# A change to a kernel

A Trainium2 kernel in raw Bass. Each change is traced through the code before it is run; then its result is given, and at the end why.

## The inputs

From the reference program:

~~~python
kernel_name = 'mk_rec_standalone_d1_rec_6c5955'
_drawn_inputs = setup_inputs
def setup_inputs(seed: int = 0):
    np.random.seed(seed)
    _w = jnp.asarray
    def _rec_inputs():
        import jax
        import jax.numpy as jnp
        _rk = jax.random.key(seed)
        r_x = -0.000611745 + 1.00059 * jax.random.normal(jax.random.fold_in(_rk, 1), (1024, 39, 16), jnp.float32)
        return r_x
    r_x = _rec_inputs()
    def _L0_rec_setup():
        import jax, jax.numpy as jnp
        import numpy as np
        F0 = 39
        CIN_SIZES = [128, 128, 128]
        B, D = (4096, 16)
        def _cin_forward(x, weights, biases):
            x0 = x
            xk = x
            fields = [F0] + CIN_SIZES
            outs = []
            for idx, s in enumerate(CIN_SIZES):
                fk = fields[idx]
                w = weights[idx].reshape(F0, fk, s)
                out = jnp.einsum('bid,bjd,ijs->bsd', x0, xk, w) + biases[idx][None, :, None]
                outs.append(out)
                xk = out
            res = jnp.concatenate(outs[1:], axis=1)
            return jnp.sum(res, axis=-1)
        key = jax.random.key(seed)
        ks = jax.random.split(key, 7)
        fields = [F0] + CIN_SIZES
        inp = {'x': jax.random.normal(ks[0], (B, F0, D), dtype=jnp.float32)}
        for i, s in enumerate(CIN_SIZES):
            m = fields[i] * F0
            inp[f'w{i}'] = jax.random.normal(ks[1 + 2 * i], (m, s), dtype=jnp.float32) * (2.0 / (m + s)) ** 0.5
            inp[f'b{i}'] = jax.random.normal(ks[2 + 2 * i], (s,), dtype=jnp.float32) * 0.02
        return inp
    _L0_rec_all = _L0_rec_setup()
    _L0_rec_in = {k: v for k, v in _L0_rec_all.items() if k in ('w0', 'b0', 'w1', 'b1', 'w2', 'b2', )}
    del _L0_rec_all
    return {
        "r_x": r_x,
        "L0_rec_w0": _L0_rec_in["w0"],
        "L0_rec_b0": _L0_rec_in["b0"],
        "L0_rec_w1": _L0_rec_in["w1"],
        "L0_rec_b1": _L0_rec_in["b1"],
        "L0_rec_w2": _L0_rec_in["w2"],
        "L0_rec_b2": _L0_rec_in["b2"],
    }
def setup_inputs(seed=0):
    import zlib
    import numpy as np
    out = dict(_drawn_inputs(seed))
    spreads = {}
    factors = {'L0_rec_b0': 3.951}
    for name, (base, spread) in spreads.items():
        noise = np.random.default_rng([zlib.crc32(name.encode()), seed]).standard_normal(out[name].shape)
        drawn = base * np.exp(spread * noise) if base else spread * noise
        out[name] = jnp.asarray(drawn.astype(out[name].dtype))
    for name, factor in factors.items():
        out[name] = (out[name] * factor).astype(out[name].dtype)
    return out
~~~

## The kernel

This version passes the check below.

~~~python
import concourse.bass as bass
from concourse import mybir
from contextlib import ExitStack
B, F, D, S = 1024, 39, 16, 128
N = B * D
CH = 512
NCH = N // CH
HB = 512
REP = 128 // F
R3 = REP * F
SHIFTS = (F + 1) // 2
EXTRA = 128 - R3
NT = SHIFTS // REP
FORMS = NT // 2
NZ = NT + 1
REST = 2 * (F - FORMS * EXTRA)
RH, RL = 32, 64
RK = RL + REST
NB = N // 128
BPC = CH // 128
GB = 128 // D
FX = F + 1
BATCHES = (40, 40, 40, 8)
ENDS = [sum(BATCHES[:k + 1]) for k in range(len(BATCHES))]
YB = max(BATCHES) * GB
W1P = 4
TAIL = BATCHES[-1] * GB
FIRST = ((0, 1), (1, 2), (2, BPC))
STAGES = [(0, 128 * a, 128 * e) for a, e in FIRST] + [(c, 0, CH) for c in range(1, NCH)]
LEAD = len(FIRST) - 1
NQ = -(-F // 4)
ACT_GROUPS = (1, 3, 6, 8)
RING = 6
ZR = 3
POOL_OPS = 6
SLOTS = BPC * NQ
def fields_of(q):
    return range(4 * q, min(4 * q + 4, F))
def act_groups(b):
    return ACT_GROUPS if b < NB - 1 else ACT_GROUPS[:-1]
def dve_fields(b):
    return [i for q in range(NQ) if q not in act_groups(b) for i in fields_of(q)]
ND = len(dve_fields(0))
DVE_PAIRS = {slot: (n - 1) % NZ for n, slot in enumerate((0, 5, 7, 10, 15, 17, 20))}
PE_PAIRS = {slot + 8: t for slot, t in DVE_PAIRS.items() if t < NT}
PE_PAIRS[30] = NT
PE_G = 1
PE_LAYER2 = {14 + n: range(5 * n, min(5 * n + 5, F)) for n in range(8)}
DVE_FIRST = {7: ((1, 0), (1, 1), (1, 2)), 9: ((1, 3), (1, 4), (1, 5), (1, 6))}
PE_FIRST = {8: ((1, 0), (1, 1), (1, 2)), 9: ((1, 3), (1, 4), (1, 5), (1, 6))}
DVE_FIRST.update({11 + t: ((2, t),) for t in range(NZ)})
PE_FIRST.update({12 + t: ((2, t),) for t in range(NZ)})
DVE_FIRST.update({24 + n: ((3, (n - 1) % NZ),) for n in range(NZ)})
PE_FIRST.update({27 + t: ((3, t),) for t in range(NZ)})
ACT_REST = (27, 2)
SPLIT_FIRST = {10: 1, 19: 2}
ACT_O0 = 3 * NQ + 3
DVE_O0 = 3 * NQ + 5
ACT_Y2 = 22
ACT_WEIGHTS = {0: (3, 4, 5), 1: (6,), 3: (7,), 4: (8, 9)}
DVE_WEIGHTS = {2: 6, 5: 8}
ACT_SUM = 5
ACT_COPY = 3
ACT_X = (22, 12)
STARTS = {c * BPC + a // 128: st for st, (c, a, e) in enumerate(STAGES)}
def made(st, t):
    return st * NZ + (t + 1 if st <= LEAD else (t + 1) % NZ + 1)
def used(st, t):
    return st * NZ + t + 1
def batch_of(b):
    k = next(k for k, end in enumerate(ENDS) if b < end)
    return k, b - (ENDS[k] - BATCHES[k])
def w1_part(q):
    return slice(W1P * q, min(W1P * q + W1P, F))
NW = -(-F // W1P)
def macs(g):
    b, q = divmod(g, NQ)
    return b * ND + len([i for i in dve_fields(b) if i < 4 * q + 4])
def taken(g):
    b, q = divmod(g, NQ)
    return b * len(ACT_GROUPS) + len([a for a in act_groups(b) if a <= q])
def ring():
    bank, user, last, turn = [], [], {}, 0
    for g in range(NB * NQ):
        b = g // NQ
        if turn == RING - 1 and any(end <= b < end + 3 for end in ENDS):
            turn = 0
        bank.append(turn)
        user.append(last.get(turn))
        last[turn] = g
        turn = (turn + 1) % RING
    return bank, user
BANK, USER = ring()
LENT = [max(g for g in range(end * NQ) if BANK[g] == RING - 1) for end in ENDS]
def cin_kernel(nc: bass.Bass, xp, xq, xr, xt, w0, b0, w1, b1, w2, b2, out, tail):
    f32, f32r = mybir.dt.float32, mybir.dt.float32r
    ALU, ACT = mybir.AluOpType, mybir.ActivationFunctionType
    ctx = ExitStack()
    with ctx:
        def sb(name, shape, dt=f32):
            return ctx.enter_context(nc.sbuf_tensor(name, shape, dt))
        def sem(name):
            return ctx.enter_context(nc.semaphore(name))
        w1h = sb("w1h", [128, F, S], f32r)
        w1l = sb("w1l", [128, F, S], f32r)
        w2s = sb("w2s", [128, F, S])
        w0s = sb("w0s", [128, NZ, S])
        w0r = sb("w0r", [RK, S], f32r)
        bias = sb("bias", [128, 3])
        b2x = sb("b2x", [128, 1])
        b1row = sb("b1row", [128, S])
        b2row = sb("b2row", [TAIL, S])
        xn = sb("xn", [128, 2, BPC, F])
        xd = sb("xd", [128, 2, 2, BPC, GB, FX], f32r)
        xe = sb("xe", [128, 2, 2, BPC, FX], f32r)
        xa = sb("xa", [128, 2, FORMS, CH])
        xs = sb("xs", [128, NT, CH])
        xb = sb("xb", [RK, 2, CH])
        z = sb("z", [128, ZR, CH])
        zb = sb("zb", [RK, CH])
        zr = sb("zr", [RK, CH], f32r)
        o0h = sb("o0h", [128, 2, CH], f32r)
        o0l = sb("o0l", [128, 2, CH], f32r)
        tm = sb("tm", [128, len(ACT_GROUPS), HB])
        su = sb("su", [128, HB])
        hs = sb("hs", [128, 2, S])
        acc = sb("acc", [128, 2, 2, S])
        o1t = sb("o1t", [128, S])
        o1h = sb("o1h", [128, S], f32r)
        o1l = sb("o1l", [128, S], f32r)
        gs = sb("gs", [128, FX, YB])
        y2 = sb("y2", [128, YB])
        y2t = sb("y2t", [TAIL, S])
        w1raw = gs[:, 0:F, 0:S]
        xb0 = gs[0:REST, 0:2 * BPC, YB - S:YB].rearrange("p (a k) s -> p a k s", a=2)
        w0b = tm[:, 0:2, :].rearrange("p a b -> p (a b)")[:, 0:NZ * S].rearrange("p (t s) -> p t s", t=NZ)
        p_p = [ctx.enter_context(nc.psum_tensor(f"p{k}", [128, HB], f32)) for k in range(RING)]
        g_p = ctx.enter_context(nc.psum_tensor("g_p", [128, HB], f32))
        o0_p = ctx.enter_context(nc.psum_tensor("o0_p", [128, CH], f32))
        y2_p = p_p[RING - 1]
        w1_in = [sem(f"w1_in{q}") for q in range(NW)]
        w2_in, w0_in, bias_in, b1_in, b2_in = sem("w2_in"), sem("w0_in"), sem("bias_in"), sem("b1_in"), sem("b2_in")
        tail_ready, last_ready = sem("tail_ready"), sem("last_ready")
        xn_in = [sem(f"xn_in{k}") for k in range(2)]
        xa_in = [sem(f"xa_in{k}") for k in range(2)]
        first_in = [sem(f"first_in{k}") for k in range(LEAD + 1)]
        xd_in = [sem(f"xd_in{k}") for k in range(2)]
        xs_in, xb_in = [sem(f"xs_in{t}") for t in range(NT)], sem("xb_in")
        w0h_ready, w0r_ready = sem("w0h_ready"), sem("w0r_ready")
        zh_ready, zr_ready = sem("zh_ready"), sem("zr_ready")
        xd_set, xh_ready, xl_ready = sem("xd_set"), sem("xh_ready"), sem("xl_ready")
        o1h_ready, o1l_ready = sem("o1h_ready"), sem("o1l_ready")
        w0_ready, w1h_ready, b2_ready = sem("w0_ready"), sem("w1h_ready"), sem("b2_ready")
        w1l_ready = [sem(f"w1l_ready{q}") for q in range(NW)]
        z_ready, z_used = sem("z_ready"), sem("z_used")
        o0h_ready, o0l_ready = sem("o0h_ready"), sem("o0l_ready")
        p_ready, mac_done, t_ready, pool_done = sem("p_ready"), sem("mac_done"), sem("t_ready"), sem("pool_done")
        g_summed, g_ready = sem("g_summed"), sem("g_ready")
        y2_summed, y2_ready = sem("y2_summed"), sem("y2_ready")
        y1_stored, y2_stored = sem("y1_stored"), sem("y2_stored")
        def low_weights(eng, q):
            eng.wait_ge(w1h_ready, q + 1)
            at = w1_part(q)
            eng.tensor_tensor(w1l[:, at, :], w1raw[:, at, :], w1h[:, at, :].bitcast(f32), ALU.subtract)\
               .then_inc(w1l_ready[q], 1)
        block = ctx.enter_context(nc.Block())
        @block.sync
        def _(sp):
            def load_pairs(st):
                c, a, e = STAGES[st]
                cols = slice(c * CH + a, c * CH + e)
                if c >= 2:
                    sp.wait_ge(z_ready, (st - 1) * NZ)
                if c == 0:
                    sp.dma_start(xa[:, 0, :, a:e], xq[:, :, cols]).then_inc(first_in[st], 16)
                    sp.dma_start(xs[:, :, a:e], xp[:, :, cols]).then_inc(first_in[st], 16)
                    for k in range(2):
                        sp.dma_start(xb0[:, k, a // S:e // S, :],
                                     xr[0:REST, k, cols].rearrange("p (k s) -> p k s", s=S)).then_inc(first_in[st], 16)
                    return
                if c >= 2:
                    sp.wait_ge(z_ready, made(st - 1, NT))
                sp.dma_start(xb[:, :, :], xr[:, :, cols]).then_inc(xb_in, 16)
                sp.dma_start(xa[:, c % 2, :, :], xq[:, :, cols]).then_inc(xa_in[c % 2], 16)
                for t in range(NT):
                    sp.wait_ge(z_ready, made(st - 1, t))
                    sp.dma_start(xs[:, t, :], xp[:, t, cols]).then_inc(xs_in[t], 16)
            def load_rows(c):
                if c >= 2:
                    sp.wait_ge(mac_done, macs((c - 1) * BPC * NQ - 1))
                    sp.wait_ge(t_ready, taken((c - 1) * BPC * NQ - 1))
                    sp.wait_ge(xl_ready, c - 1)
                sp.dma_start(xn[:, c % 2, :, :], xt[:, c * BPC:(c + 1) * BPC, :]).then_inc(xn_in[c % 2], 16)
            def load_diagonal(c):
                if c == 0:
                    sp.wait_ge(xd_set, 3)
                if c >= 2:
                    sp.wait_ge(g_summed, (c - 1) * BPC)
                sp.wait_ge(xl_ready, c + 1)
                for b in range(GB):
                    sp.dma_start(xd[D * b:D * b + D, c % 2, :, :, b, :].bitcast(f32),
                                 xe[D * b:D * b + D, c % 2, :, :, :].bitcast(f32)).then_inc(xd_in[c % 2], 16)
            def store_y1(k):
                at, n = (ENDS[k] - BATCHES[k]) * GB, BATCHES[k] * GB
                sp.wait_ge(g_ready, ENDS[k])
                sp.dma_start(out[0:S, at:at + n], gs[:, F, 0:n]).then_inc(y1_stored, 16)
            def store_y2(k):
                at, n = (ENDS[k] - BATCHES[k]) * GB, BATCHES[k] * GB
                sp.wait_ge(y2_ready, k + 1)
                sp.dma_start(out[S:2 * S, at:at + n], y2[:, 0:n]).then_inc(y2_stored, 16)
            load_pairs(0)
            for q in range(NW):
                at = w1_part(q)
                sp.dma_start(w1raw[:, at, :], w1[:, at, :]).then_inc(w1_in[q], 16)
            load_pairs(1)
            load_pairs(2)
            sp.dma_start(b2row[:, :], b2.rearrange("(a s) -> a s", a=1).broadcast_to([TAIL, S])).then_inc(b2_in, 16)
            load_rows(1)
            load_diagonal(0)
            load_pairs(LEAD + 1)
            load_pairs(LEAD + 2)
            load_diagonal(1)
            for c in range(2, NCH):
                load_rows(c)
                if (c - 1) * BPC in ENDS:
                    store_y1(ENDS.index((c - 1) * BPC))
                if c + 1 < NCH:
                    load_pairs(LEAD + c + 1)
                load_diagonal(c)
                if c == 4:
                    sp.dma_start(w2s[:, :, :], w2[:, :, :]).then_inc(w2_in, 16)
                for k, end in enumerate(ENDS):
                    if c - 2 == end // BPC:
                        store_y2(k)
            store_y2(len(ENDS) - 2)
            store_y1(len(ENDS) - 1)
            sp.wait_ge(tail_ready, 1)
            sp.dma_start(tail[:, :], y2t[:, :]).then_inc(y2_stored, 16)
            sp.wait_ge(y1_stored, len(ENDS) * 16)
            sp.wait_ge(y2_stored, len(ENDS) * 16)
        @block.gpsimd
        def _(pool):
            pool.memset(xe[:, :, 0, :, F:FX].bitcast(f32), 1.0).then_inc(xd_set, 1)
            pool.memset(xe[:, :, 1, :, F:FX].bitcast(f32), 0.0).then_inc(xd_set, 1)
            pool.memset(xd[:, :, :, :, :, :].bitcast(f32), 0.0).then_inc(xd_set, 1)
            for q in range(1, NW, 2):
                low_weights(pool, q)
            def low_rest(c, sums):
                pool.wait_ge(zh_ready, c)
                pool.wait_ge(pool_done, sums)
                pool.tensor_tensor(zr[RL:RK, :], zb[RL:RK, :], zr[RL:RK, :].bitcast(f32), ALU.subtract)\
                    .then_inc(zr_ready, 1)
                pool.wait_ge(zr_ready, c)
            def low_sum(b):
                pool.wait_ge(o1h_ready, b + 1)
                pool.wait_ge(pool_done, (b + 1) * POOL_OPS + 1)
                if b:
                    pool.wait_ge(g_summed, b)
                pool.tensor_tensor(o1l[:, :], o1t[:, :], o1h[:, :].bitcast(f32), ALU.subtract).then_inc(o1l_ready, 1)
                pool.wait_ge(o1l_ready, b + 1)
            def low_x(c, sums):
                pool.wait_ge(xh_ready, c + 1)
                pool.wait_ge(pool_done, sums)
                pool.tensor_tensor(xe[:, c % 2, 1, :, 0:F], xn[:, c % 2, :, :],
                                   xe[:, c % 2, 0, :, 0:F].bitcast(f32), ALU.subtract).then_inc(xl_ready, 1)
                pool.wait_ge(xl_ready, c + 1)
            for b in range(NB):
                n = b * POOL_OPS
                pool.wait_ge(t_ready, 4 * b + 2)
                pool.tensor_tensor(su[:, :], tm[:, 0, :], tm[:, 1, :], ALU.add).then_inc(pool_done, 1)
                if b:
                    low_sum(b - 1)
                if b == 0 or b == 3:
                    low_x(b // 3, n + 1)
                elif b % BPC == 1 and 0 < b // BPC < NCH - 1:
                    low_x(b // BPC + 1, n + 1)
                if b % BPC == 0 and 0 < b // BPC < NCH - 1:
                    low_rest(b // BPC + 1, n + 1)
                for k in range(2, len(act_groups(b))):
                    pool.wait_ge(t_ready, 4 * b + k + 1)
                    pool.wait_ge(pool_done, n + k - 1)
                    pool.tensor_tensor(su[:, :], su[:, :], tm[:, k, :], ALU.add).then_inc(pool_done, 1)
                if b == 2:
                    low_rest(1, n + 3)
                n += len(act_groups(b)) - 4
                pool.wait_ge(pool_done, n + 3)
                pool.tensor_tensor(hs[:, :, :].rearrange("p a s -> p (a s)"), su[:, 0:2 * S], su[:, 2 * S:4 * S],
                                   ALU.add).then_inc(pool_done, 1)
                if b == NB - 1:
                    break
                pool.wait_ge(pool_done, n + 4)
                pool.wait_ge(mac_done, (b + 1) * ND)
                pool.tensor_tensor(hs[:, :, :], hs[:, :, :], acc[:, b % 2, :, :], ALU.add).then_inc(pool_done, 1)
                pool.wait_ge(pool_done, n + 5)
                pool.tensor_tensor(o1t[:, :], hs[:, 0, :], hs[:, 1, :], ALU.add).then_inc(pool_done, 1)
        @block.scalar
        def _(act):
            for k, dst in enumerate((w0s, w0b)):
                act.dma_start(dst[:, 0:NZ, :], w0[k]).then_inc(w0_in, 16)
            with nc.allow_non_contiguous_dma(reason="short bias columns"):
                for k, b in ((0, b0), (2, b2)):
                    act.dma_start(bias[:, k:k + 1], b.rearrange("(s a) -> s a", a=1)).then_inc(bias_in, 16)
            act.dma_start(xn[:, 0, :, :], xt[:, 0:BPC, :]).then_inc(xn_in[0], 16)
            act.dma_start(b1row[:, :], b1.rearrange("(a s) -> a s", a=1).broadcast_to([128, S])).then_inc(b1_in, 16)
            def high_weights(q):
                act.wait_ge(w1_in[q], 16)
                act.activation(w1h[:, w1_part(q), :], w1raw[:, w1_part(q), :], ACT.Copy).then_inc(w1h_ready, 1)
            def split_o0(st):
                c, a, e = STAGES[st]
                act.wait_ge(z_used, used(st, NT))
                act.activation(o0h[:, c % 2, a:e], o0_p[:, a:e], ACT.Identity, bias=bias[:, 0:1]).then_inc(o0h_ready, 1)
            def high_rest(c):
                st = LEAD + c
                act.wait_ge(z_ready, made(st, NT))
                act.wait_ge(z_used, used(st - 1, NT))
                act.activation(zr[:, :], zb[:, :], ACT.Copy).then_inc(zh_ready, 1)
            def scale_group(b, q):
                g, k = b * NQ + q, ACT_GROUPS.index(q)
                if b:
                    act.wait_ge(pool_done, (b - 1) * POOL_OPS + max(k, 1))
                elif k == 0:
                    act.wait_ge(w0_ready, 3)
                act.wait_ge(p_ready, g + 1)
                for j, i in enumerate(fields_of(q)):
                    mul = act.activation(tm[:, k, S * j:S * j + S], p_p[BANK[g]][:, S * j:S * j + S], ACT.Copy,
                                         scale=xn[:, b // BPC % 2, b % BPC, i:i + 1])
                mul.then_inc(t_ready, 1)
            def high_sum(b):
                act.wait_ge(pool_done, (b + 1) * POOL_OPS)
                if b:
                    act.wait_ge(g_summed, b)
                    act.wait_ge(o1l_ready, b)
                act.activation(o1h[:, :], o1t[:, :], ACT.Copy).then_inc(o1h_ready, 1)
            def high_x(c):
                act.wait_ge(xn_in[c % 2], (c // 2 + 1) * 16)
                if c >= 2:
                    act.wait_ge(xd_in[c % 2], c // 2 * 16 * GB)
                act.activation(xe[:, c % 2, 0, :, 0:F], xn[:, c % 2, :, :], ACT.Copy).then_inc(xh_ready, 1)
            def copy_g(b):
                k, n = batch_of(b)
                if k and n == 0:
                    act.wait_ge(y1_stored, k * 16)
                act.wait_ge(g_summed, b + 1)
                at = n * GB
                act.activation(gs[:, :, at:at + GB], g_p[:, 0:GB * FX].rearrange("p (b f) -> p f b", b=GB),
                               ACT.Copy).then_inc(g_ready, 1)
            def finish_y2(k):
                act.wait_ge(y2_summed, k + 1)
                if k == 0:
                    act.wait_ge(b2_ready, 1)
                else:
                    act.wait_ge(y2_stored, k * 16)
                n = BATCHES[k] * GB
                act.activation(y2[:, 0:n], y2_p[:, 0:n], ACT.Identity, bias=b2x[:, 0:1]).then_inc(y2_ready, 1)
            for q in range(3):
                high_weights(q)
            act.wait_ge(bias_in, 32)
            split_o0(0)
            for c in range(NCH):
                act.wait_ge(xn_in[c % 2], (c // 2 + 1) * 16)
                for slot in range(SLOTS):
                    b, q = c * BPC + slot // NQ, slot % NQ
                    if slot == ACT_Y2 and c * BPC in ENDS:
                        finish_y2(ENDS.index(c * BPC))
                    if c == 0 and slot in SPLIT_FIRST:
                        split_o0(SPLIT_FIRST[slot])
                    if c == 0 and slot in ACT_WEIGHTS:
                        for k in ACT_WEIGHTS[slot]:
                            high_weights(k)
                    if c == 0 and slot == 5:
                        act.wait_ge(w0_ready, 3)
                        act.activation(w0r[:, :], w0s[0:RK, NT, :], ACT.Copy).then_inc(w0h_ready, 1)
                    if slot == ACT_REST[c > 0] and c + 1 < NCH:
                        high_rest(c + 1)
                    if q == ACT_COPY and b >= 2:
                        if b == 2:
                            for k in range(NW):
                                act.wait_ge(w1l_ready[k], 1)
                        copy_g(b - 2)
                    if q == ACT_SUM and b:
                        high_sum(b - 1)
                    if slot == 5 and c == 0:
                        high_x(0)
                    if slot == ACT_X[c > 0] and c + 1 < NCH:
                        high_x(c + 1)
                    if q in act_groups(b):
                        scale_group(b, q)
                    if slot == ACT_O0 and c + 1 < NCH:
                        split_o0(LEAD + c + 1)
            copy_g(NB - 2)
            copy_g(NB - 1)
        @block.vector
        def _(dve):
            def make_pairs(st, t):
                v = st * NT + t
                c, a, e = STAGES[st]
                if c == 0 and t == 0:
                    dve.wait_ge(first_in[st], 64)
                if t == NT:
                    p = RK if c else REST
                    if c:
                        dve.wait_ge(xb_in, 16 * c)
                    if c == 1:
                        dve.wait_ge(z_used, used(LEAD, NT))
                    elif c:
                        dve.wait_ge(zr_ready, c - 1)
                    to, of = zb[0:p, a:e], [xb[0:p, k, a:e] for k in range(2)]
                    if c == 0:
                        to, of = to.rearrange("p (k s) -> p k s", s=S), [xb0[:, k, a // S:e // S, :] for k in range(2)]
                    dve.tensor_tensor(to, of[0], of[1], ALU.mult).then_inc(z_ready, 1)
                    return
                if c:
                    dve.wait_ge(xs_in[t], 16 * c)
                if c and t == 0:
                    dve.wait_ge(xa_in[c % 2], (c + 1) // 2 * 16)
                if v >= ZR:
                    dve.wait_ge(z_used, used(*divmod(v - ZR, NT)))
                dve.tensor_tensor(z[:, v % ZR, 0:e - a], xs[:, t, a:e], xa[:, c % 2, t // 2, a:e], ALU.mult)\
                   .then_inc(z_ready, 1)
            def split_low(st):
                c, a, e = STAGES[st]
                dve.wait_ge(o0h_ready, st + 1)
                dve.scalar_tensor_tensor(out=o0l[:, c % 2, a:e], in0=o0_p[:, a:e], scalar=bias[:, 0:1],
                                         in1=o0h[:, c % 2, a:e].bitcast(f32), op0=ALU.add, op1=ALU.subtract)\
                   .then_inc(o0l_ready, 1)
            def mac_group(b, q):
                g = b * NQ + q
                dve.wait_ge(p_ready, g + 1)
                for j, i in enumerate(fields_of(q)):
                    n = dve_fields(b).index(i)
                    src, dst = p_p[BANK[g]][:, S * j:S * j + S], acc[:, b % 2, n % 2, :]
                    if n == 0 and b >= 2:
                        dve.wait_ge(pool_done, (b - 2) * POOL_OPS + 5)
                    if n == 1:
                        dve.tensor_scalar(dst, src, xn[:, b // BPC % 2, b % BPC, i:i + 1], None, ALU.mult).then_inc(mac_done, 1)
                        continue
                    if n >= 2:
                        dve.wait_ge(mac_done, b * ND + n - 1)
                    dve.scalar_tensor_tensor(out=dst, in0=src, scalar=xn[:, b // BPC % 2, b % BPC, i:i + 1],
                                             in1=dst if n else b1row[:, :], op0=ALU.mult, op1=ALU.add)\
                       .then_inc(mac_done, 1)
            dve.wait_ge(w0_in, 32)
            def pair_weights(a, e):
                dve.tensor_tensor(w0s[:, a:e, :], w0s[:, a:e, :], w0b[:, a:e, :], ALU.add).then_inc(w0_ready, 1)
            pair_weights(0, 2)
            make_pairs(0, 0)
            make_pairs(0, 1)
            pair_weights(2, 4)
            pair_weights(4, NZ)
            for t in range(2, NZ):
                make_pairs(0, t)
            low_weights(dve, 0)
            dve.wait_ge(bias_in, 32)
            split_low(0)
            for q in (2, 4):
                low_weights(dve, q)
            dve.tensor_scalar(b2x[:, :], bias[:, 2:3], float(D), None, ALU.mult).then_inc(b2_ready, 1)
            dve.wait_ge(b1_in, 16)
            for c in range(NCH):
                dve.wait_ge(xn_in[c % 2], (c // 2 + 1) * 16)
                for slot in range(SLOTS):
                    if c == 0:
                        if slot == 13:
                            dve.wait_ge(w0h_ready, 1)
                            dve.tensor_tensor(w0r[RH:RH + REST, :], w0s[RH:RH + REST, NT, :],
                                              w0r[RH:RH + REST, :].bitcast(f32), ALU.subtract).then_inc(w0r_ready, 1)
                        if slot in DVE_WEIGHTS:
                            low_weights(dve, DVE_WEIGHTS[slot])
                        for st, t in DVE_FIRST.get(slot, ()):
                            make_pairs(st, t)
                        if slot in SPLIT_FIRST:
                            split_low(SPLIT_FIRST[slot])
                    elif slot in DVE_PAIRS and c + 1 < NCH:
                        make_pairs(LEAD + c + 1, DVE_PAIRS[slot])
                    if slot == DVE_O0 and c + 1 < NCH:
                        split_low(LEAD + c + 1)
                    b, q = c * BPC + slot // NQ, slot % NQ
                    if q not in act_groups(b):
                        mac_group(b, q)
            dve.wait_ge(pool_done, (NB - 1) * POOL_OPS + 3)
            dve.wait_ge(mac_done, (NB - 1) * ND + len(dve_fields(NB - 1)))
            dve.tensor_tensor(hs[:, :, :], hs[:, :, :], acc[:, (NB - 1) % 2, :, :], ALU.add).then_inc(last_ready, 1)
            dve.wait_ge(last_ready, 1)
            dve.wait_ge(o1l_ready, NB - 1)
            dve.wait_ge(g_summed, NB - 1)
            dve.tensor_tensor(o1h[:, :], hs[:, 0, :], hs[:, 1, :], ALU.add).then_inc(o1h_ready, 1)
            dve.tensor_tensor(o1t[:, :], hs[:, 0, :], hs[:, 1, :], ALU.add).then_inc(last_ready, 1)
            dve.wait_ge(last_ready, 2)
            dve.wait_ge(o1h_ready, NB)
            dve.tensor_tensor(o1l[:, :], o1t[:, :], o1h[:, :].bitcast(f32), ALU.subtract).then_inc(o1l_ready, 1)
            dve.wait_ge(b2_in, 16)
            dve.wait_ge(y2_summed, len(ENDS))
            dve.scalar_tensor_tensor(out=y2t[:, :], in0=b2row[:, :], scalar=float(D), in1=y2_p[0:TAIL, 0:S],
                                     op0=ALU.mult, op1=ALU.add).then_inc(tail_ready, 1)
        @block.tensor
        def _(pe):
            def layer0(st, t):
                v = st * NT + t
                c, a, e = STAGES[st]
                if t == NT and c:
                    pe.wait_ge(zr_ready, c)
                    if c == 1:
                        pe.wait_ge(w0r_ready, 1)
                    pe.matmul(o0_p[:, a:e], w0r[:, :], zr[:, a:e], start=False, stop=True).then_inc(z_used, 1)
                    return
                pe.wait_ge(z_ready, made(st, t))
                if t == 0 and st:
                    pe.wait_ge(o0l_ready, st)
                at, rows = (w0s[:, t, :], z[:, v % ZR, 0:e - a]) if t < NT else (w0s[0:REST, t, :], zb[0:REST, a:e])
                pe.matmul(o0_p[:, a:e], at, rows, start=(t == 0), stop=(t == NT)).then_inc(z_used, 1)
            def consumed(g):
                if g % NQ in act_groups(g // NQ):
                    pe.wait_ge(t_ready, taken(g))
                else:
                    pe.wait_ge(mac_done, macs(g))
            def group(b, q):
                g, c = b * NQ + q, b // BPC
                if b < 1:
                    pe.wait_ge(w1h_ready, fields_of(q)[-1] // W1P + 1)
                    pe.wait_ge(w1l_ready[fields_of(q)[-1] // W1P], 1)
                if q == 0 and b in STARTS:
                    pe.wait_ge(o0h_ready, STARTS[b] + 1)
                    pe.wait_ge(o0l_ready, STARTS[b] + 1)
                if USER[g] is not None:
                    consumed(USER[g])
                    k = len([end for end in ENDS if end <= b])
                    if BANK[g] == RING - 1 and k and USER[g] // NQ < ENDS[k - 1]:
                        pe.wait_ge(y2_ready, k)
                cols = slice(b % BPC * 128, b % BPC * 128 + 128)
                high, low = o0h[:, c % 2, cols], o0l[:, c % 2, cols]
                fs = slice(fields_of(q)[0], fields_of(q)[-1] + 1)
                dst = p_p[BANK[g]][:, 0:S * len(fields_of(q))]
                wh, wl = (w[:, fs, :].rearrange("p i s -> p (i s)") for w in (w1h, w1l))
                pe.matmul(dst, high, wh, start=True, stop=False)
                pe.matmul(dst, high, wl, start=False, stop=False)
                pe.matmul(dst, low, wh, start=False, stop=True).then_inc(p_ready, 1)
            def g_sum(b):
                c, k = b // BPC, b % BPC
                pe.wait_ge(o1l_ready, b + 1)
                if k == 0:
                    pe.wait_ge(xd_in[c % 2], (c // 2 + 1) * 16 * GB)
                if b:
                    pe.wait_ge(g_ready, b)
                xh, xl = (xd[:, c % 2, a, k, :, :].rearrange("p b f -> p (b f)") for a in range(2))
                dst = g_p[:, 0:GB * FX]
                pe.matmul(dst, o1h[:, :], xh, start=True, stop=False)
                pe.matmul(dst, o1h[:, :], xl, start=False, stop=False)
                pe.matmul(dst, o1l[:, :], xh, start=False, stop=True).then_inc(g_summed, 1)
            def layer2(k, fields):
                n = BATCHES[k] * GB
                if fields[0] == 0:
                    pe.wait_ge(g_ready, ENDS[k])
                    consumed(LENT[k])
                    if k == 0:
                        pe.wait_ge(w2_in, 16)
                    else:
                        pe.wait_ge(y2_ready, k)
                for i in fields:
                    mm = pe.matmul(y2_p[:, 0:n], w2s[:, i, :], gs[:, i, 0:n], start=(i == 0), stop=(i == F - 1))
                if fields[-1] == F - 1:
                    mm.then_inc(y2_summed, 1)
            for t in range(NZ):
                pe.wait_ge(w0_ready, 1 if t < 2 else 2 if t < 4 else 3)
                layer0(0, t)
            for c in range(NCH):
                for slot in range(SLOTS):
                    b, q = c * BPC + slot // NQ, slot % NQ
                    if c * BPC in ENDS and slot in PE_LAYER2:
                        layer2(ENDS.index(c * BPC), PE_LAYER2[slot])
                    if c and slot in PE_PAIRS and c + 1 < NCH:
                        layer0(LEAD + c + 1, PE_PAIRS[slot])
                    group(b, q)
                    if c == 0:
                        for st, t in PE_FIRST.get(slot, ()):
                            layer0(st, t)
                    if q == PE_G and b >= 2:
                        g_sum(b - 2)
                    if b == NB - 1 and q == NQ - 1:
                        g_sum(b - 1)
            g_sum(NB - 1)
            pe.wait_ge(g_ready, NB)
            consumed(LENT[-1])
            pe.wait_ge(y2_ready, len(ENDS) - 1)
            for i in range(F):
                mm = pe.matmul(y2_p[0:TAIL, 0:S], gs[:, i, 0:TAIL], w2s[:, i, :], start=(i == 0), stop=(i == F - 1))
            mm.then_inc(y2_summed, 1)
def kernel(**inputs):
    import numpy as np
    import concourse.bacc as bacc
    from concourse.bass_utils import run_bass_kernel_spmd
    x = np.asarray(inputs["r_x"])
    by_field = np.ascontiguousarray(x.transpose(1, 0, 2).reshape(F, N))
    first, second = np.zeros((128, NZ), int), np.zeros((128, NZ), int)
    held = np.ones((128, NZ), bool)
    held[:, NT] = False
    f = np.arange(F)
    for t in range(NT):
        for k in range(REP):
            first[F * k:F * k + F, t], second[F * k:F * k + F, t] = f, (f + REP * t + k) % F
        g = t // 2 * EXTRA + np.arange(EXTRA)
        first[R3:, t], second[R3:, t] = g, (g + REP * NT + t % 2) % F
    g = np.arange(FORMS * EXTRA, F)
    for at in (0, RH, RL):
        first[at:at + REST, NT] = np.concatenate([g, g])
        second[at:at + REST, NT] = np.concatenate([(g + REP * NT) % F, (g + REP * NT + 1) % F])
        held[at:at + REST, NT] = True
    rest = np.zeros((RK, 2, N), np.float32)
    for k, of in enumerate((first, second)):
        rest[held[:RK, NT], k] = by_field[of[:RK, NT][held[:RK, NT]]]
    arrays = {
        "xp": np.ascontiguousarray(by_field[second[:, :NT]]),
        "xq": np.ascontiguousarray(by_field[first[:, 0:NT:2]]),
        "xr": rest,
        "xt": np.ascontiguousarray(x.transpose(0, 2, 1).reshape(NB, 128, F).transpose(1, 0, 2)),
    }
    w = np.asarray(inputs["L0_rec_w0"]).reshape(F, F, S)
    pairs = np.zeros((2, 128, NZ, S), np.float32)
    pairs[0][held] = w[first, second][held]
    apart = held & (first != second)
    pairs[1][apart] = w[second, first][apart]
    arrays["w0"] = pairs
    arrays["b0"] = np.ascontiguousarray(inputs["L0_rec_b0"])
    for k in (1, 2):
        arrays[f"w{k}"] = np.ascontiguousarray(
            np.asarray(inputs[f"L0_rec_w{k}"]).reshape(F, 128, S).transpose(1, 0, 2))
        arrays[f"b{k}"] = np.ascontiguousarray(inputs[f"L0_rec_b{k}"])
    nc = bacc.Bacc("TRN2", target_bir_lowering=False, num_devices=1)
    ap = {n: nc.dram_tensor(n, a.shape, mybir.dt.float32, kind="ExternalInput").ap() for n, a in arrays.items()}
    out = nc.dram_tensor("out", (2 * S, B), mybir.dt.float32, kind="ExternalOutput").ap()
    tail = nc.dram_tensor("tail", (TAIL, S), mybir.dt.float32, kind="ExternalOutput").ap()
    cin_kernel(nc, ap["xp"], ap["xq"], ap["xr"], ap["xt"], ap["w0"], ap["b0"], ap["w1"], ap["b1"], ap["w2"], ap["b2"], out, tail)
    got = run_bass_kernel_spmd(nc, [arrays], core_ids=[0]).results[0]
    result = np.array(got["out"].T)
    result[B - TAIL:, S:] = got["tail"]
    return result
~~~

## The check

Each version is built for the chip and then run in the instruction-level simulator with its race detector on. The run must end, and the outputs must be finite and agree with the reference within bounds. A version can fail by a data race, a semaphore race, a deadlock, NaN or inf, wrong values, a read of memory that it has not written, or a refusal by the build. The simulator fills memory that was never written with NaN and refuses most reads of bytes that still belong to an earlier tile.

## Change 1, to the kernel above

~~~diff
--- before.py
+++ after.py
@@ -39,7 +39,7 @@
 def act_groups(b):
     return ACT_GROUPS if b < NB - 1 else ACT_GROUPS[:-1]
 def dve_fields(b):
-    return [i for q in range(NQ) if q not in act_groups(b) for i in fields_of(q)]
+    return [i for q in range(NQ) if q not in act_groups(b) for i in fields_of(q) if i]
 ND = len(dve_fields(0))
 DVE_PAIRS = {slot: (n - 1) % NZ for n, slot in enumerate((0, 5, 7, 10, 15, 17, 20))}
 PE_PAIRS = {slot + 8: t for slot, t in DVE_PAIRS.items() if t < NT}
@@ -57,7 +57,7 @@
 ACT_O0 = 3 * NQ + 3
 DVE_O0 = 3 * NQ + 5
 ACT_Y2 = 22
-ACT_WEIGHTS = {0: (3, 4, 5), 1: (6,), 3: (7,), 4: (8, 9)}
+ACT_WEIGHTS = {0: (3,), 1: (4, 5), 2: (6,), 3: (7,), 4: (8, 9)}
 DVE_WEIGHTS = {2: 6, 5: 8}
 ACT_SUM = 5
 ACT_COPY = 3
@@ -123,6 +123,7 @@
         o0l = sb("o0l", [128, 2, CH], f32r)
         tm = sb("tm", [128, len(ACT_GROUPS), HB])
         su = sb("su", [128, HB])
+        t0 = sb("t0", [128, S])
         hs = sb("hs", [128, 2, S])
         acc = sb("acc", [128, 2, 2, S])
         o1t = sb("o1t", [128, S])
@@ -131,6 +132,7 @@
         gs = sb("gs", [128, FX, YB])
         y2 = sb("y2", [128, YB])
         y2t = sb("y2t", [TAIL, S])
+        y2e = sb("y2e", [TAIL, S])
         w1raw = gs[:, 0:F, 0:S]
         xb0 = gs[0:REST, 0:2 * BPC, YB - S:YB].rearrange("p (a k) s -> p a k s", a=2)
         w0b = tm[:, 0:2, :].rearrange("p a b -> p (a b)")[:, 0:NZ * S].rearrange("p (t s) -> p t s", t=NZ)
@@ -139,10 +141,11 @@
         o0_p = ctx.enter_context(nc.psum_tensor("o0_p", [128, CH], f32))
         y2_p = p_p[RING - 1]
         w1_in = [sem(f"w1_in{q}") for q in range(NW)]
-        w2_in, w0_in, bias_in, b1_in, b2_in = sem("w2_in"), sem("w0_in"), sem("bias_in"), sem("b1_in"), sem("b2_in")
-        tail_ready, last_ready = sem("tail_ready"), sem("last_ready")
+        w2_in, w0_in, bias_in, b1_in, b2_in = sem("w2_in"), [sem(f"w0_in{k}") for k in range(2)], sem("bias_in"), sem("b1_in"), sem("b2_in")
+        tail_ready, last_ready, odd_ready = sem("tail_ready"), sem("last_ready"), sem("odd_ready")
         xn_in = [sem(f"xn_in{k}") for k in range(2)]
         xa_in = [sem(f"xa_in{k}") for k in range(2)]
+        ahead_in = sem("ahead_in")
         first_in = [sem(f"first_in{k}") for k in range(LEAD + 1)]
         xd_in = [sem(f"xd_in{k}") for k in range(2)]
         xs_in, xb_in = [sem(f"xs_in{t}") for t in range(NT)], sem("xb_in")
@@ -155,6 +158,7 @@
         z_ready, z_used = sem("z_ready"), sem("z_used")
         o0h_ready, o0l_ready = sem("o0h_ready"), sem("o0l_ready")
         p_ready, mac_done, t_ready, pool_done = sem("p_ready"), sem("mac_done"), sem("t_ready"), sem("pool_done")
+        t0_ready = sem("t0_ready")
         g_summed, g_ready = sem("g_summed"), sem("g_ready")
         y2_summed, y2_ready = sem("y2_summed"), sem("y2_ready")
         y1_stored, y2_stored = sem("y1_stored"), sem("y2_stored")
@@ -172,8 +176,12 @@
                 if c >= 2:
                     sp.wait_ge(z_ready, (st - 1) * NZ)
                 if c == 0:
-                    sp.dma_start(xa[:, 0, :, a:e], xq[:, :, cols]).then_inc(first_in[st], 16)
-                    sp.dma_start(xs[:, :, a:e], xp[:, :, cols]).then_inc(first_in[st], 16)
+                    k = 0 if st else 1
+                    if st == 0:
+                        sp.dma_start(xa[:, 0, 0:1, a:e], xq[:, 0:1, cols]).then_inc(ahead_in, 16)
+                        sp.dma_start(xs[:, 0:2, a:e], xp[:, 0:2, cols]).then_inc(ahead_in, 16)
+                    sp.dma_start(xa[:, 0, k:FORMS, a:e], xq[:, k:FORMS, cols]).then_inc(first_in[st], 16)
+                    sp.dma_start(xs[:, 2 * k:NT, a:e], xp[:, 2 * k:NT, cols]).then_inc(first_in[st], 16)
                     for k in range(2):
                         sp.dma_start(xb0[:, k, a // S:e // S, :],
                                      xr[0:REST, k, cols].rearrange("p (k s) -> p k s", s=S)).then_inc(first_in[st], 16)
@@ -295,8 +303,9 @@
                 pool.tensor_tensor(o1t[:, :], hs[:, 0, :], hs[:, 1, :], ALU.add).then_inc(pool_done, 1)
         @block.scalar
         def _(act):
-            for k, dst in enumerate((w0s, w0b)):
-                act.dma_start(dst[:, 0:NZ, :], w0[k]).then_inc(w0_in, 16)
+            for part, at in enumerate((slice(0, 2), slice(2, NZ))):
+                for k, dst in enumerate((w0s, w0b)):
+                    act.dma_start(dst[:, at, :], w0[k][:, at, :]).then_inc(w0_in[part], 16)
             with nc.allow_non_contiguous_dma(reason="short bias columns"):
                 for k, b in ((0, b0), (2, b2)):
                     act.dma_start(bias[:, k:k + 1], b.rearrange("(s a) -> s a", a=1)).then_inc(bias_in, 16)
@@ -314,6 +323,13 @@
                 act.wait_ge(z_ready, made(st, NT))
                 act.wait_ge(z_used, used(st - 1, NT))
                 act.activation(zr[:, :], zb[:, :], ACT.Copy).then_inc(zh_ready, 1)
+            def scale_first(b):
+                g = b * NQ
+                act.wait_ge(p_ready, g + 1)
+                if b:
+                    act.wait_ge(mac_done, (b - 1) * ND + 2)
+                act.activation(t0[:, :], p_p[BANK[g]][:, 0:S], ACT.Copy, scale=xn[:, b // BPC % 2, b % BPC, 0:1])\
+                   .then_inc(t0_ready, 1)
             def scale_group(b, q):
                 g, k = b * NQ + q, ACT_GROUPS.index(q)
                 if b:
@@ -383,18 +399,24 @@
                         high_x(0)
                     if slot == ACT_X[c > 0] and c + 1 < NCH:
                         high_x(c + 1)
+                    if q == 0:
+                        scale_first(b)
                     if q in act_groups(b):
                         scale_group(b, q)
                     if slot == ACT_O0 and c + 1 < NCH:
                         split_o0(LEAD + c + 1)
             copy_g(NB - 2)
             copy_g(NB - 1)
+            act.wait_ge(y2_summed, len(ENDS))
+            act.activation(y2e[:, :], y2_p[TAIL:2 * TAIL, 0:S], ACT.Copy).then_inc(odd_ready, 1)
         @block.vector
         def _(dve):
             def make_pairs(st, t):
                 v = st * NT + t
                 c, a, e = STAGES[st]
-                if c == 0 and t == 0:
+                if st == 0 and t == 0:
+                    dve.wait_ge(ahead_in, 32)
+                if c == 0 and t == (0 if st else 2):
                     dve.wait_ge(first_in[st], 64)
                 if t == NT:
                     p = RK if c else REST
@@ -427,27 +449,30 @@
                 g = b * NQ + q
                 dve.wait_ge(p_ready, g + 1)
                 for j, i in enumerate(fields_of(q)):
+                    if i == 0:
+                        continue
                     n = dve_fields(b).index(i)
                     src, dst = p_p[BANK[g]][:, S * j:S * j + S], acc[:, b % 2, n % 2, :]
                     if n == 0 and b >= 2:
                         dve.wait_ge(pool_done, (b - 2) * POOL_OPS + 5)
                     if n == 1:
-                        dve.tensor_scalar(dst, src, xn[:, b // BPC % 2, b % BPC, i:i + 1], None, ALU.mult).then_inc(mac_done, 1)
-                        continue
+                        dve.wait_ge(t0_ready, b + 1)
                     if n >= 2:
                         dve.wait_ge(mac_done, b * ND + n - 1)
                     dve.scalar_tensor_tensor(out=dst, in0=src, scalar=xn[:, b // BPC % 2, b % BPC, i:i + 1],
-                                             in1=dst if n else b1row[:, :], op0=ALU.mult, op1=ALU.add)\
-                       .then_inc(mac_done, 1)
-            dve.wait_ge(w0_in, 32)
+                                             in1=dst if n >= 2 else t0[:, :] if n else b1row[:, :],
+                                             op0=ALU.mult, op1=ALU.add).then_inc(mac_done, 1)
+            dve.wait_ge(w0_in[0], 32)
             def pair_weights(a, e):
                 dve.tensor_tensor(w0s[:, a:e, :], w0s[:, a:e, :], w0b[:, a:e, :], ALU.add).then_inc(w0_ready, 1)
             pair_weights(0, 2)
             make_pairs(0, 0)
             make_pairs(0, 1)
+            dve.wait_ge(w0_in[1], 32)
             pair_weights(2, 4)
+            make_pairs(0, 2)
             pair_weights(4, NZ)
-            for t in range(2, NZ):
+            for t in range(3, NZ):
                 make_pairs(0, t)
             low_weights(dve, 0)
             dve.wait_ge(bias_in, 32)
@@ -491,7 +516,10 @@
             dve.wait_ge(b2_in, 16)
             dve.wait_ge(y2_summed, len(ENDS))
             dve.scalar_tensor_tensor(out=y2t[:, :], in0=b2row[:, :], scalar=float(D), in1=y2_p[0:TAIL, 0:S],
-                                     op0=ALU.mult, op1=ALU.add).then_inc(tail_ready, 1)
+                                     op0=ALU.mult, op1=ALU.add).then_inc(last_ready, 1)
+            dve.wait_ge(last_ready, 2 + 1)
+            dve.wait_ge(odd_ready, 1)
+            dve.tensor_tensor(y2t[:, :], y2t[:, :], y2e[:, :], ALU.add).then_inc(tail_ready, 1)
         @block.tensor
         def _(pe):
             def layer0(st, t):
@@ -582,7 +610,8 @@
             consumed(LENT[-1])
             pe.wait_ge(y2_ready, len(ENDS) - 1)
             for i in range(F):
-                mm = pe.matmul(y2_p[0:TAIL, 0:S], gs[:, i, 0:TAIL], w2s[:, i, :], start=(i == 0), stop=(i == F - 1))
+                at = i % 2 * TAIL
+                mm = pe.matmul(y2_p[at:at + TAIL, 0:S], gs[:, i, 0:TAIL], w2s[:, i, :], start=(i < 2), stop=(i >= F - 2))
             mm.then_inc(y2_summed, 1)
 def kernel(**inputs):
     import numpy as np
~~~

### Trace

1. Hunks in order.
 - `dve_fields` drops field 0, which changes ND, `macs` and every `mac_done` count.
 - `ACT_WEIGHTS` moves parts 4, 5 to slot 1 and 6 to slot 2 (`w1h_ready` timing).
 - New SBUF `t0` [128,128] and `y2e` [64,128].
 - `w0_in` becomes a list of two; `odd_ready`, `ahead_in` and `t0_ready` are new.
 - `load_pairs(0)` sends form 0 and pairs 0, 1 ahead.
 - ACT loads `w0s`/`w0b` in two parts.
 - `scale_first(b)` is new: ACT reads field 0 of group q=0 in PSUM and writes `t0`.
 - ACT ends by copying `y2_p[TAIL:2 * TAIL]` into `y2e`.
 - `make_pairs` waits are split.
 - `mac_group` skips field 0; n=1 adds `t0`.
 - The DVE prologue is reordered.
 - The DVE tail adds `y2e`.
 - The last PE loop alternates two partition halves of `y2_p`.

2. Counts. DVE groups are 0, 2, 4, 5, 7, 9, formerly 4+4+4+4+4+3 = 23 fields. Now ND = 22, and the last block has 26. `macs(g)` for q=0 is b*22+3, for q=2 b*22+7. `mac_group` does `continue` before any increment on i=0, so group 0 increments 3 times. The Pool's `(b + 1) * ND` and the DVE's `(NB - 1) * ND + len(...)` both derive from the same list. Counts agree.

3. Early input. NT=6, FORMS=3. `ahead_in` gets 16 for xa form 0 and 16 for xs 0:2; `make_pairs(0,0)` waits 32, and t=1 uses form 0 and xs 1, both covered. `first_in[0]` receives xa 1:3, xs 2:6 and two xb0 loads, 4*16 = 64, awaited at t==2, before forms 1, 2 and the rest. For st=1, 2, k=0 gives the full loads, with the wait at t==0. The inner `for k in range(2)` reuses k only after its last use. Only full totals are awaited, so the Trainium skill's warning about partial DMA counts does not apply.

4. Weights w0. Part 0 (two DMAs, 32) covers `pair_weights(0, 2)`; part 1 (32) is awaited before `pair_weights(2, 4)`. `w0_ready` still goes 1, 2, 3, matching PE's "1 if t < 2 else 2 if t < 4 else 3". `make_pairs(0, 2)` has v=2 < ZR, needing no slot wait, and keeps `z_ready` order 1..7. t=3 waits for z_used 1, given by `layer0(0, 0)`, which needs only w0_ready 1 and z_ready 1.

5. Does the first block deadlock? The DVE prologue runs `low_weights(dve, 4)`, waiting w1h_ready 5. ACT produces it at slot 1, after `scale_first(0)` at slot 0, which waits p_ready 1. PE group 0 needs w1h_ready 1, w1l_ready[0], o0h_ready 1 and o0l_ready 1. The DVE issues `low_weights(dve, 0)` and `split_low(0)` before the (2, 4) loop, so group 0 runs, ACT passes slot 0 and the DVE continues. The Pool's part 3 needs w1h 4, which ACT does at slot 0; part 5 needs 6 (slot 1); parts 7 and 9 come at slots 3 and 4. ACT's `scale_group(0,1)` needs only w1l_ready[1], from Pool with w1h 2. DVE slot 2 needs w1h 7, given at ACT slot 2, which follows p_ready 2. `scale_group(0,3)` needs groups 2 and 3: part 2 from the DVE prologue, part 3 from Pool. No cycle.

6. Later `scale_first`. At slot 10, `split_o0(1)` is placed before it, so group (1,0)'s o0h_ready 2 precedes the p_ready wait; at slot 20 the split was at 19. For b=40 (an END), group (40,0) needs o0 of its chunk, split at ACT slot 33 and DVE slot 35 of the chunk before. The user of its bank is some five or six groups earlier in block 39, already passed by ACT, or done by the DVE without needing ACT's block 40. Bank 5 returns at b ≥ 43, slot 30 onward, after `finish_y2` at slot 22. For b=127 the pattern is the same. Closed.

7. t0 ordering. Who writes it before the first read? ACT, with `t0_ready` b+1 awaited at n==1. Overwrite at block b waits `mac_done` (b-1)*22+2; in order on one queue, those are n=0 and n=1 of block b-1, so the t0 reader has finished. b=0 has no earlier reader.

8. Group-0 bank reuse. PE waits mac_done b*22+3. That includes n=1, which waited for t0_ready b+1, so ACT's read is behind it too. xn reuse in `load_rows` rests on the same mac count. acc: n=1 writes half 1 with no own Pool wait, but n=0's wait for `(b - 2) * POOL_OPS + 5` stands before it on the DVE. The n≥2 waits give b*22+n-1 as before. Values: b1row + field 1, t0 (field 0) + field 2, and the chain on; nothing lost or doubled.

9. Is a PSUM bank conflict open? ACT reads columns 0:128 of the group-0 bank and the DVE's n=0 reads columns 128:256 of the same bank; both wait p_ready, which orders neither read after the other. They are unordered. By the Trainium skill's PSUM page two engines reading one bank and quadrant at once collide on silicon. As accesses to bytes, these are two reads of disjoint columns, and no write falls between them: the earlier PE write is awaited by both and the next one is behind step 8. Whether the simulator's detector counts read against read is not shown. This stays the open risk.

10. Tail. TAIL = 64. Even i writes partitions 0:64, odd i 64:128, with M=64 stationary and start partitions 0 and 64. `start=(i < 2)` opens each half once: i=0 clears quadrants 0–1 and i=1 quadrants 2–3, as the Trainium skill's zero region is per bank and written quadrants. Stops fall on 37 and 38. The increment rides i=38, and matmuls complete in order. Before them, `consumed(LENT[-1])` and y2_ready 3 clear earlier readers. y2_summed reaches 4 = len(ENDS). ACT reads quadrants 2–3, the DVE 0–1, so no shared quadrant. `y2e` is written at partitions 0:64 before odd_ready 1. `last_ready` was 2 and becomes 3, awaited; the add then reads two SBUF operands starting at partition 0, and tail_ready fires once before the store. ACT's end wait follows `copy_g(NB - 1)`, which PE needs first; no cycle.

11. Space: two new tiles of 512 bytes each. The passing tiles add to about 204,300 bytes; 205,300 remains under about 208 KiB.

12. Weighing: counts, start-up order, t0 hand-off and split accumulation all close. The riskiest new access is `scale_first`'s read of the group-0 bank; the lines that close its byte hazards are `act.wait_ge(p_ready, g + 1)`, `dve.wait_ge(t0_ready, b + 1)` and PE's `mac_done` wait. The same-bank read pair remains a possible conflict, but carries no write. The forecast is a pass.

Verdict before the run: it passes the check (chance of passing: 72 in 100).

### Result

The version failed with a data race.

~~~text
PsumBankConflict: PSUM bank conflict (core 0): Activation READ(p4) and the earlier DVE READ(p4) both use PSUM bank 4, partitions 0-31, and nothing orders them: the earlier instruction is DVE instruction #48 and engine Activation is only synchronized with DVE instructions through #47.
Prior Instruction I-8496 : DVE TensorScalarPtr wait:S[p_ready]>=11 out=[dt.float32@acc_set+256:[[512, 128], [1, 128]]] in=[dt.float32@p4_set+128:[[512, 128], [1, 128]], dt.float32@xn_set+40:[[312, 128], [1, 1]], dt.float32@b1row_set:[[128, 128], [1, 128]]] op0=AluOpType.mult reverse0=False op1=AluOpType.add reverse1=False apply_transpose=False is_tensor_scalar_addr=False is_scalar_tensor_tensor=True is_tensor_tensor_scan=False negate_second_output=False  update:S[mac_done]++1
Current Instruction I-3908 : ACT Activation wait:S[mac_done]>=2 out=[dt.float32@t0_set:[[128, 128], [1, 128]]] in=[dt.float32@p4_set:[[512, 128], [1, 128]], 0, dt.float32@xn_set+39:[[312, 128], [1, 1]], 0] func=ActivationFunctionType.Copy  update:S[t0_ready]++1
~~~

## Trying a fix

Step 9 found it. The Activation read of p4 with mac_done>=2 is `scale_first(1)`; the DVE read at p4_set+128 after p_ready>=11 is field 1, n=0. The wait on `t0_ready` guards n=1 and what follows it but not n=0, so it is moved before n=0, ordering every read of the shared bank.

~~~diff
--- before.py
+++ after.py
@@ -456,5 +456,5 @@
                     if n == 0 and b >= 2:
                         dve.wait_ge(pool_done, (b - 2) * POOL_OPS + 5)
-                    if n == 1:
+                    if n == 0:
                         dve.wait_ge(t0_ready, b + 1)
                     if n >= 2:
~~~

Field 1 is n=0 in every block, so all three DVE reads of the bank now follow the ACT read, and n=1 inherits the wait for `t0`. `scale_first(b)` needs only two increments of block b-1, so no cycle appears; no count or size changes. A later fault could still show in the tail, where the two halves of `y2_p` share a bank, but their quadrants differ. A pass is likely. Chance of passing: 87 in 100.

The patched version passed the check.

The run confirms that the wait before n=0 ends the reported conflict without a deadlock; the patched version was not run on a chip. The patch cures the fault, giving up only the overlap of the two reads. The forecast's "needs only two increments of block b-1" is false: `p_ready` brings in PE's bank wait, at b=1 for group 4 of block 0, 11 increments, all earlier work, so still no cycle.

## Why change 1 failed

The Trainium skill's PSUM page and the message give the rule: two engines must not access one bank and quadrant together, reads against reads and disjoint columns included. On trn2 reads that overlap in time raise `PSUM_COLLISION` and mostly return wrong data, so a chip's results could be harmed. Before the change, each filled bank of group results had one reading engine, since the DVE alone read group 0.

The trace in hindsight. Step 9 reached the exact pair and then failed to follow it. It wrote that "Whether the simulator's detector counts read against read is not shown" and that "no write falls between them", treating a PSUM bank as a matter of bytes. The PSUM page says that ScalarE reads collide with VectorE reads even at disjoint columns, which was enough to count the unordered pair as a fault of the kernel.

Step 12 repeated the error by ranking this as merely possible. Step 5's "needs only w1l_ready[1]" leaves out the wait `act.wait_ge(w0_ready, 3)` in `scale_group(0, 1)`; it makes no cycle, since the DVE issues `pair_weights(4, NZ)` before any wait on ACT but those on `w0_in`, whose DMAs ACT issues before any wait of its own.

Step 9 was also too broad in calling the pair unordered in every block. At block 0, `low_weights(dve, 4)` waits for `w1h_ready` 5, which ACT gives at slot 1, after `scale_first(0)`; step 5 had traced this order. Step 8's "ACT's read is behind it too" is right for PE's reuse of the bank, but it does not order the n=0 read. The counts of step 2 and the `t0` hand-off of step 7 hold, and the patched version keeps both.

To carry over. When a change gives a second engine part of a PSUM bank's contents to read, check that something orders every access by one engine against every access by the other to that bank and quadrant, in either direction, even if both only read disjoint columns.
